# Two-layer forward pass: retention with router, then state space with adapters

A Trainium2 kernel in Tile, and a series of changes to it. Each change is traced through the code, then its result is given.

The kernel runs a retention layer, a routed feed-forward, a state-space layer and low-rank adapters over 1024 tokens, kept as two halves of four 128-token tiles. Python loops walk units of heads in software-pipelined steps (`STEP1`, `STEP3` and their `SIDE` variants), so that one unit's scores and products are interleaved with the next unit's projections. TensorE multiplies F32R high and low parts into PSUM tags `x`, `o`, `g` (two buffers each) and `t`, `y` (one each); ScalarE makes the high parts and the `Exp`, `Ln` and `Silu` calls, VectorE subtracts to get the low parts (GpSimd does so for the streamed weights), and GpSimd masks and adds. Weights stream through two `raw` buffers and are split in list order. Data dependencies, slot releases per tag, manual edges around activation-table loads and a few `keep_in_program_order` marks order the work.

## The inputs

The reference program's inputs, by name, type and shape:

~~~text
L0_attn_hidden_states: float32 [4, 256, 512]
L0_attn_Wq: float32 [4096, 512]
L0_attn_Wk: float32 [1024, 512]
L0_attn_Wv: float32 [1024, 512]
L0_attn_Wo: float32 [512, 4096]
L0_attn_Wg: float32 [4096, 512]
L0_attn_Win: float32 [32, 512]
L0_attn_dt_bias: float32 [32]
L0_attn_A_log_bias: float32 [32]
L0_attn_gnorm_w: float32 [128]
L0_ffn_router_weight: float32 [64, 512]
L0_ffn_router_bias: float32 [64]
L0_ffn_expert_bias: float32 [64, 512]
L1_attn_in_proj_w: float32 [18560, 512]
L1_attn_conv_w: float32 [10240, 1, 4]
L1_attn_conv_b: float32 [10240]
L1_attn_dt_bias: float32 [128]
L1_attn_A_log: float32 [128]
L1_attn_D: float32 [128]
L1_attn_norm_w: float32 [8192]
L1_attn_out_proj_w: float32 [512, 8192]
L1_ffn_A: float32 [64, 16, 512]
L1_ffn_B: float32 [64, 512, 16]
L1_ffn_Wr: float32 [64, 512]
~~~

## The kernel

This version passes the check below. Parts that the changes do not touch are left out, as marked.

~~~python
from contextlib import ExitStack
from itertools import islice
import numpy as np
import concourse.bass as bass
import concourse.tile as tile
from concourse import mybir
from concourse.masks import make_identity
from concourse._compat import with_exitstack
F32 = mybir.dt.float32
F32R = mybir.dt.float32r
AF = mybir.ActivationFunctionType
ALU = mybir.AluOpType
AX = mybir.AxisListType
PSUM = bass.MemoryType.PSUM
P = 128
NB, SEQ, HID = 4, 256, 512
NT = NB * SEQ // P
KC = HID // P
HT = NT // 2
FREE = HT * P
EPS = 1e-5
GONE = -30000.0
YB = 3
LONE1, FIRST3, LONE3 = 3, 1, 2
PUMP = 1
AHEAD = 0
BANK1, BANK3 = "o", "x"
LATE = (0, 3)
STEP1 = "K S0 W T S1 S2 W G0 G1 K C K P U A0 K W P A1 T P P Q0 N0 W W N1 Q1 T T W K D F".split()
SIDE1 = "S0 W G0 T P K C W W P P W S1 K G1 S2 U P A0 N0 A1 P Q0 T W T F W N1 K Q1 T T D W W".split()
STEP3 = "W T0 M0 B I0 W I1 T1 O0 G0 W W O1 W M1 W P O2 W W G1 P W O3 D0 D1 W W".split()
SIDE3 = "T0 I0 I1 M0 P B P P O0 W O1 G0 T1 G1 W W P M1 O2 O3 W P W P D0 D1 E E".split()
def mid(ap, n):
    return ap.unsqueeze(1).to_broadcast([ap.shape[0], n, ap.shape[1]])
def last(ap, n):
    return ap.unsqueeze(2).to_broadcast([ap.shape[0], ap.shape[1], n])
class Ctx:
    pass
def constants(k, tc, pool):
    nc = tc.nc
    k.ident = pool.tile([P, P], F32, name="ident")
    make_identity(nc, k.ident)
    k.upper = pool.tile([P, P], F32, name="upper")
# ... lines 44 to 48 left out
    k.lower = pool.tile([P, P], F32, name="lower")
# ... lines 50 to 54 left out
    k.ones = pool.tile([P, 1], F32, name="ones")
    nc.gpsimd.memset(k.ones, 1.0)
    k.mean = pool.tile([P, P], F32R, name="mean")
    nc.vector.tensor_scalar(k.mean, k.ident, 0.0, 1.0 / P, ALU.mult, ALU.add)
    k.eps = pool.tile([P, 1], F32, name="eps")
    nc.gpsimd.memset(k.eps, EPS)
    k.neghalf = pool.tile([P, 4], F32, name="neghalf")
    nc.gpsimd.memset(k.neghalf, -0.5)
def moments(k, tc, t, tag):
    nc = tc.nc
    stats = k.small([P, 6], f"stats_{tag}_{t}", "ln_stats")
    nc.vector.bn_stats(stats, k.x[t])
    mv = k.small([P, 2], f"mv_{tag}_{t}", "ln_mv", 6)
    nc.vector.bn_aggr(mv, stats)
    rstd = k.small([P, 1], f"rstd_{tag}_{t}", "ln_rstd", 6)
    nc.gpsimd.tensor_scalar_add(rstd, mv[:, 1:2], EPS)
    nc.gpsimd.tensor_tensor(rstd, rstd, k.neghalf[:, 0:1], ALU.pow)
    return mv[:, 0:1], rstd
def centre(k, tc, t, of, tag, into="xn"):
    bufs = 1 if into == "xn" else 2
    xn = k.wk.tile([P, HID], F32, tag=into, name=f"xn_{tag}_{t}", bufs=bufs)
    tc.nc.vector.tensor_scalar(xn, k.x[t], *of, ALU.subtract, ALU.mult)
    return xn
def turned(k, tc, xn, name):
    ps = k.psum.tile([P, KC, P], F32, tag=k.bank, name=f"ps_{name}")
    for c in range(KC):
        tc.nc.tensor.transpose(ps[:, c, :], xn[:, c * P:(c + 1) * P], k.ident)
    return ps
def normalize(k, tc, half, tag, into=("xn",)):
    nc = tc.nc
    tiles = [HT * half + at for at in range(HT)]
    of = [moments(k, tc, t, tag) for t in tiles]
    ahead = len(into)
    xns = [centre(k, tc, tiles[at], of[at], tag, into[at]) for at in range(ahead)]
    yield
    for at, t in enumerate(tiles):
        xn = xns[at]
        ps = turned(k, tc, xn, f"xn_{tag}_{t}")
        hi, lo = (part[:, :, at * P:at * P + P] for part in k.xs[half])
        nc.scalar.copy(hi, ps)
        nc.vector.tensor_tensor(lo, ps, hi.bitcast(F32), ALU.subtract)
        if at + ahead < HT:
            xns.append(centre(k, tc, tiles[at + ahead], of[at + ahead], tag, into[at % ahead]))
        yield
def split(k, tc, w, name, tag, late=False):
    nc = tc.nc
    n = w.shape[1]
    bufs = 3 if tag == "w" else 2
    hi = k.wp.tile([P, 2, HID], F32R, tag=tag + "h", name=f"{name}_h", bufs=bufs)[:, 0:n, :]
    lo = k.wp.tile([P, 2, HID], F32R, tag=tag + "l", name=f"{name}_l", bufs=bufs)[:, 0:n, :]
    high = nc.scalar.copy(hi, w)
    if late:
        tc.keep_in_program_order(high)
    nc.gpsimd.tensor_tensor(lo, w, hi.bitcast(F32), ALU.subtract)
    return hi, lo
class Weights:
    def __init__(self, k, tc):
        self.k, self.tc = k, tc
        self.all, self.at, self.due = [], 0, -1
    def add(self, src, name, tag):
        n = len(self.all)
        one = Ctx()
        one.src, one.name, one.tag, one.raw = src, name, tag, None
        self.all.append(one)
        def parts():
            self.until(n)
            return one.parts
        parts.n = n
        return parts
    def load(self, n):
        if n < len(self.all) and self.all[n].raw is None:
            one = self.all[n]
            one.raw = self.k.wp.tile([P, 2, HID], F32, tag="raw", name=f"raw_{one.name}")
            self.tc.nc.sync.dma_start(one.raw, one.src)
    def until(self, n):
        while self.at <= n:
            one = self.all[self.at]
            self.load(self.at)
            one.parts = split(self.k, self.tc, one.raw, one.name, one.tag, self.at in LATE)
            one.raw = one
            self.at += 1
            self.load(self.at)
            self.load(self.at + 1)
    def step(self):
        if self.at <= self.due:
            self.until(self.at)
def chunk(w, n):
    return [part[:, n, :].rearrange("p (c m) -> p c m", c=KC) for part in w]
def proj(k, tc, w, half, name, tag="x"):
    bufs = 1 if tag in "ty" else 2
    ps = k.psum.tile([P, FREE], F32, tag=tag, name=f"ps_{name}", bufs=bufs)
    x = k.xs[half]
    terms = [(w[0], x[0]), (w[0], x[1]), (w[1], x[0])]
    for c in range(KC):
        for n, (a, b) in enumerate(terms):
            tc.nc.tensor.matmul(
                ps, a[:, c, :], b[:, c, :], start=(c == 0 and n == 0), stop=(c == KC - 1 and n == 2)
            )
    return ps
def steps_of(k, tc, half, w, n, bias, amp, top, dt, start, cum, tag, spare, weigh=False, into="xn"):
    nc = tc.nc
    ps = proj(k, tc, w, half, f"dt{tag}_{half}", k.bank)
    room = k.wk.tile([P, FREE], F32, tag=into, name=f"room{tag}_{half}", bufs=1 if into == "xn" else 2)
# ... lines 158 to 160 left out
    ps = k.psum.tile([P, HT, n], F32, tag=k.bank, name=f"ps_v{tag}_{half}")
# ... lines 162 to 165 left out
    spare = k.wk.tile([P, FREE], F32, tag=spare, name=f"e{tag}_{half}", bufs=4)
# ... lines 167 to 188 left out
    ps = k.psum.tile([n, HT, P], F32, tag=k.bank, name=f"ps_cum{tag}_{half}")
# ... lines 190 to 198 left out
    ps = k.psum.tile([P, 2, 2, n], F32, tag=k.bank, name=f"ps_in{tag}_{half}")
# ... lines 200 to 207 left out
    ps = k.psum.tile([P, 2, n], F32, tag=k.bank, name=f"ps_tail{tag}_{half}")
    nc.tensor.matmul(ps, k.lower, al[:, 0::2, :], start=True, stop=True)
    if weigh:
        nc.vector.tensor_scalar_max(e, dt, 1.2e-38)
        k.act(e, e, AF.Ln)
        nc.vector.tensor_tensor(across, ps, e[:, :, 0, :], ALU.add)
        nc.vector.tensor_tensor(within, within, e, ALU.add)
    else:
        nc.vector.tensor_copy(across, ps)
    yield
def exponents(k, tc, cum, start, name):
    nc = tc.nc
    gb = k.wk.tile([P, 2, 4, P], F32, tag="gb", name=f"gb_{name}")
    nc.sync.dma_start(
        gb.rearrange("p z q l -> p z (q l)"),
        cum.rearrange("z h f -> z (h f)").partition_broadcast(P),
    )
    m = k.wk.tile([P, 3, 4, P], F32, tag="m", name=f"m_{name}")
    for blk, engine in enumerate((nc.vector, nc.gpsimd, nc.gpsimd)):
        at = start[:, blk].rearrange("p h b -> p (h b)")
        engine.tensor_tensor(m[:, blk], gb[:, min(blk, 1)], last(at, P), ALU.add)
    causal = m[:, 0:2].rearrange("p z q l -> p (z q) l")
    nc.gpsimd.affine_select(
        out=causal, in_=causal, compare_op=ALU.is_ge, fill=GONE, base=0,
        pattern=[[0, 8], [1, P]], channel_multiplier=-1,
    )
    k.act(m, m, AF.Exp)
    return m
def retention(k, tc, io, arrive, begun, done, tail):
    nc = tc.nc
    NH, NG = 32, 8
    with ExitStack() as st:
        only = st.enter_context(tc.tile_pool(name="s1", bufs=2))
        dram = st.enter_context(tc.tile_pool(name="s1d", bufs=1, space=bass.MemoryType.DRAM))
# ... lines 242 to 246 left out
        qs = k.wk.tile([P, 2, 2, FREE], F32R, tag="big", name="qs")
        cum = [dram.tile([2, NH, FREE // 2], F32, name=f"cum1_{half}") for half in range(2)]
# ... lines 249 to 253 left out
        win = k.wk.tile([P, KC, P], F32, tag="yh", name="win", bufs=YB)
# ... lines 255 to 258 left out
        wd = [k.wk.tile([P, KC, P], F32R, tag="yl", name=f"win_{part}", bufs=YB) for part in "hl"]
        nc.scalar.copy(wd[0], win)
        nc.vector.tensor_tensor(wd[1], win, wd[0].bitcast(F32), ALU.subtract)
        def steps(half):
            dt = k.small([P, 2, 2, NH], f"dt1_{half}", "lg", 1)
            yield from steps_of(
                k, tc, half, wd, NH, bias, amp, None, dt, start[:, half], cum[half], "1", "y", True,
                "gb",
            )
        def rope(ps, hi, lo, name):
            ps = ps.rearrange("p (b s) -> p b s", b=2)
            t1 = k.wk.tile([P, 2, SEQ], F32, tag="cv", name=f"r1_{name}")
            one = nc.vector.tensor_tensor(t1, ps, mid(cos, 2), ALU.mult)
            if name == "k_0_0":
                tc.keep_in_program_order(one)
            t2 = k.wk.tile([P, 2, SEQ], F32, tag="xd", name=f"r2_{name}")
            nc.vector.tensor_tensor(t2[0:64], ps[64:128], mid(sin[64:128], 2), ALU.mult)
            nc.vector.tensor_tensor(t2[64:128], ps[0:64], mid(sin[0:64], 2), ALU.mult)
            nc.gpsimd.tensor_tensor(t1, t1, t2, ALU.add)
            t1 = t1.rearrange("p b s -> p (b s)")
            nc.scalar.copy(hi, t1)
            nc.vector.tensor_tensor(lo, t1, hi.bitcast(F32), ALU.subtract)
        def keys(g, half, w):
            nm = f"{g}_{half}"
            kk = [k.wk.tile([P, FREE], F32R, tag="a", name=f"k{part}_{nm}", bufs=4) for part in "hl"]
            rope(proj(k, tc, chunk(w, 0), half, f"k_{nm}"), *kk, f"k_{nm}")
            yield
            vT = k.wk.tile([P, FREE], F32, tag="sq", name=f"vT_{nm}", bufs=1)
            nc.scalar.copy(vT, proj(k, tc, chunk(w, 1), half, f"v_{nm}"))
            ps = k.psum.tile([P, HT, P], F32, tag="x", name=f"ps_vt_{nm}")
            for t in range(HT):
                nc.tensor.transpose(ps[:, t, :], vT[:, t * P:t * P + P], k.ident)
            v = k.wk.tile([P, HT, P], F32, tag="sg", name=f"v_{nm}", bufs=4)
            nc.scalar.copy(v, ps)
            kv[half] = kk, v
            yield
        def decays(u):
            hs = slice(u.h0, u.h0 + 2)
            u.m = exponents(k, tc, cum[u.half][:, hs, :], start[:, u.half, :, hs], f"1_{u.name}")
        def queries(u, w, h):
            nm = f"q_{u.name}_{h}"
            rope(proj(k, tc, chunk(w, h), u.half, nm), qs[:, 0, h, :], qs[:, 1, h, :], nm)
        def gates(u, w, h, bank="x"):
            nc.scalar.copy(
                u.sg[:, h, :], proj(k, tc, chunk(w, h), u.half, f"g1_{u.name}_{h}", bank)
            )
        def scores(u, blk, tag):
            kh, kl = u.kk
            zj, zi = ((0, 0), (1, 1), (0, 1))[blk]
            ps = k.psum.tile([P, 4, P], F32, tag=tag, name=f"ps_sc_{u.name}_{blk}", bufs=1)
            for b in range(2):
                aj = slice((2 * b + zj) * P, (2 * b + zj) * P + P)
                ai = slice((2 * b + zi) * P, (2 * b + zi) * P + P)
                for i, (a, q) in enumerate(((kh, 0), (kh, 1), (kl, 0))):
                    nc.tensor.matmul(
                        ps[:, b::2, :], a[:, aj], qs[:, q, :, ai], start=(i == 0), stop=(i == 2)
                    )
            m = u.m[:, blk]
            nc.vector.tensor_tensor(m, m, ps, ALU.mult)
        def attend(u, z):
            blocks = (((0, 0),), ((0, 2), (1, 1)))[z]
            nm = f"{u.name}_{z}"
            ps = k.psum.tile([P, 4, P], F32, tag="g", name=f"ps_y1_{nm}")
            for b in range(2):
                for i, (zj, blk) in enumerate(blocks):
                    nc.tensor.matmul(
                        ps[:, b::2, :], u.v[:, 2 * b + zj, :], u.m[:, blk, b::2, :],
                        start=(i == 0), stop=(i == len(blocks) - 1),
                    )
            u.ps_y[z] = ps
        def square(u, z):
            nm = f"{u.name}_{z}"
            ps = u.ps_y[z]
            sq = only.tile([P, 4, P], F32, tag="sq", name=f"sq1_{nm}", bufs=1)
            sh, sl = u.sq[z] = [
                k.wk.tile([P, 4, P], F32R, tag="sqs", name=f"s{part}1_{nm}") for part in "hl"
            ]
            nc.scalar.activation(sq, ps, AF.Square)
            nc.scalar.activation(sh, ps, AF.Square)
            nc.vector.tensor_tensor(sl, sq, sh.bitcast(F32), ALU.subtract)
            sg = u.sg.rearrange("p h (b z l) -> p z (h b) l", b=2, z=2)[:, z]
            nc.vector.tensor_tensor(sg, sg, ps, ALU.mult)
        def norm(u, z, tag):
            nm = f"{u.name}_{z}"
            sh, sl = u.sq[z]
            ps_m = k.psum.tile([P, 4, P], F32, tag=tag, name=f"ps_m1_{nm}", bufs=1)
            nc.tensor.matmul(ps_m, k.mean, sh, start=True, stop=False)
            nc.tensor.matmul(ps_m, k.mean, sl, start=False, stop=True)
            r = only.tile([P, 4, P], F32, tag="rms", name=f"rms1_{nm}")
            k.act(r, ps_m, AF.Ln, bias=k.eps)
            k.act(r, r, AF.Exp, scale=-0.5)
            sg = u.sg.rearrange("p h (b z l) -> p z (h b) l", b=2, z=2)[:, z]
            nc.vector.scalar_tensor_tensor(r, r, gnorm, sg, ALU.mult, ALU.mult)
            hi = k.wk.tile([P, 4, P], F32R, tag="y", name=f"yh1_{nm}", bufs=4)
            lo = k.wk.tile([P, 4, P], F32R, tag="y", name=f"yl1_{nm}", bufs=4)
            nc.scalar.copy(hi, r)
            nc.vector.tensor_tensor(lo, r, hi.bitcast(F32), ALU.subtract)
            u.y[z] = hi, lo
        def finish(u, z):
            wh, wl = u.w.o()
            yh, yl = u.y[z]
            for b in range(2):
                t = HT * u.half + 2 * b + z
                ps = k.psum.tile([P, HID], F32, tag="o", name=f"ps_o1_{u.name}_{z}{b}")
# ... lines 363 to 372 left out
        for gs in [[g] for g in range(NG - LONE1)] + [range(NG - LONE1, NG)]:
            unit = [(g, hp, half) for g in gs for hp in range(2) for half in range(2)]
            if len(gs) > 1 or gs[0] == NG - 1:
                unit.sort(key=lambda one: one[2])
            for g, hp, half in unit:
                u = Ctx()
                u.g, u.hp, u.half, u.h0, u.name = g, hp, half, 4 * g + 2 * hp, f"{g}_{hp}_{half}"
                u.ps_y, u.sq, u.y = {}, {}, {}
                units.append(u)
        before = None
        gnorm = k.small([P, 1], "gnorm")
        add = k.weights.add
        for u in units:
            if before is not None and (before.g, before.hp) == (u.g, u.hp):
                u.w = before.w
            else:
                u.w = w = Ctx()
                if u.hp == 0:
                    w.kv = add(io["L0_kv"][u.g], f"wkv_{u.name}", "w")
                w.q = add(io["L0_attn_Wq"][u.g, u.hp], f"wq_{u.name}", "w")
                w.g = add(io["L0_attn_Wg"][u.g, u.hp], f"wg_{u.name}", "w")
                w.o = add(io["L0_attn_Wo"][u.g, u.hp], f"wo1_{u.name}", "wo")
            before = u
        k.weights.load(0)
        nc.sync.dma_start(cos, io["cos"])
        nc.sync.dma_start(sin, io["sin"])
        nc.sync.dma_start(gnorm, io["L0_attn_gnorm_w"])
        k.weights.load(1)
        for i in range(-1, len(units) + 1):
            before, u, after = (
                units[j] if 0 <= j < len(units) else None for j in (i - 1, i, i + 1)
            )
            first = after is not None and all(one.half != after.half for one in units[0:i + 1])
            new = iter(())
            k.bank = "x"
# ... lines 408 to 428 left out
            def ready():
                for _ in new:
                    pass
                after.kk, after.v = kv[after.half]
                decays(after)
            def close():
                finish(before, 1)
                if all(one.half != before.half for one in units[i:]):
                    done(before.half)
            def gate(u, h):
                if h == 0:
                    u.sg = only.tile([P, 2, FREE], F32, tag="sg", name=f"sg1_{u.name}", bufs=1)
                gates(u, u.w.g(), h, "x" if i >= 0 else "g")
            def silu():
                k.act(u.sg, u.sg, AF.Silu)
            def value(z):
                attend(u, z)
                square(u, z)
            k.bank = BANK1
            step = dict(
                S=lambda z: scores(u, z, "tyt"[z]), G=lambda h: i and gate(u, h), U=silu, A=value,
                N=lambda z: norm(u, z, "yt"[z]), F=lambda: finish(u, 0), C=close,
                Q=lambda h: queries(after, after.w.q(), h),
                K=lambda: next(new, None), D=ready, P=k.pump, T=lambda: k.pump(1, True),
                W=k.weights.step,
# ... lines 454 to 469 left out
def router(k, tc, io):
    nc = tc.nc
    NE = 64
# ... lines 473 to 478 left out
    def route(half):
# ... lines 480 to 484 left out
        for at in range(HT + 1):
            if at:
                ps = k.psum.tile([P, NE], F32, tag=k.bank, name=f"ps_lg2_{tiles[at - 1]}")
# ... lines 488 to 493 left out
            if at < HT:
                tag, bufs = ("y", 4) if half else ("xd", 2)
                xT = k.wk.tile([P, KC, P], F32, tag=tag, name=f"xT_{tiles[at]}", bufs=bufs)
# ... lines 497 to 516 left out
        ps = k.psum.tile([NE, HT, P], F32, tag=k.bank, name=f"ps_t2_{half}")
        for at in range(HT):
            nc.tensor.transpose(ps[:, at, :], lg[:, at, :], k.ident)
        wT = k.wk.tile([P, HT, P], F32, tag="xd", name=f"wT2_{half}")[0:NE]
        nc.scalar.copy(wT, ps)
        yield
        for at, t in enumerate(tiles):
# ... lines 524 to 527 left out
            ps = k.psum.tile([P, HID], F32, tag=k.bank, name=f"ps_o2_{t}")
# ... lines 529 to 532 left out
def state_space(k, tc, io):
    nc = tc.nc
    NH, NG, D = 128, 8, 64
    NC = 8
    TAPS = 4
    BS, CS = 64, 72
    cw = k.const.tile([P, 80, TAPS], F32, name="cw")
    nc.sync.dma_start(cw, io["L1_attn_conv_w"])
    cb = k.const.tile([P, 80], F32, name="cb")
    nc.sync.dma_start(cb, io["L1_attn_conv_b"])
    skip = k.const.tile([P, 64], F32, name="skip")
    nc.sync.dma_start(skip, io["L1_attn_D"])
    nw = k.const.tile([P, 64], F32, name="nw")
    nc.sync.dma_start(nw, io["L1_attn_norm_w"])
    bias = k.const.tile([NH, 1], F32, name="dtb3")
    nc.sync.dma_start(bias, io["L1_attn_dt_bias"])
    amp = k.const.tile([P, NH], F32, name="amp3")
    nc.sync.dma_start(amp, io["L1_attn_A_log"].partition_broadcast(P))
    dt, start, ready = {}, {}, set()
    cum = [k.dram.tile([2, NH, FREE // 2], F32, name=f"cum3_{half}") for half in range(2)]
    own = Ctx()
    def prepare(half):
# ... lines 555 to 558 left out
        raw = k.wk.tile([P, 1, FREE], F32, tag="xn", name=f"raw_wdt_{half}", bufs=1)
# ... lines 560 to 563 left out
        def room(size, name):
            if half == 0:
                return k.const.tile([P, size], F32, name=f"{name}3_0")
            return own.only.tile([P, size], F32, name=f"{name}3_1")
# ... lines 568 to 575 left out
    def conv(ps, out, ch):
        acc = k.wk.tile([P, 2, SEQ], F32, tag="cv", name=f"conv_{k.n}")
        k.n += 1
        ps = ps.rearrange("p (b s) -> p b s", b=2)
        nc.scalar.activation(acc, ps, AF.Copy, scale=cw[:, ch, TAPS - 1:TAPS])
        for j in range(1, TAPS):
            nc.vector.scalar_tensor_tensor(
                acc[:, :, j:], ps[:, :, :SEQ - j], cw[:, ch, TAPS - 1 - j:TAPS - j],
                acc[:, :, j:], ALU.mult, ALU.add,
            )
        k.act(out, acc.rearrange("p b s -> p (b s)"), AF.Silu, bias=cb[:, ch:ch + 1])
    def group(p):
        g, half = p.g, p.half
        bc = [
            k.wk.tile([P, FREE], F32, tag="y", name=f"bc_{g}_{half}_{n}", bufs=4) for n in range(2)
        ]
        for n, first in enumerate((BS, CS)):
            conv(proj(k, tc, chunk(p.w.bc(), n), half, f"bc_{g}_{half}_{n}"), bc[n], first + g)
        s = own.only.tile([P, 3, 2, P], F32, tag="cb", name=f"cb_{g}_{half}", bufs=2)
        for b in range(2):
            ps = k.psum.tile([P, 3, P], F32, tag="x", name=f"ps_cb_{g}_{half}_{b}")
            for n, (zs, zl) in enumerate(((0, 0), (1, 1), (0, 1))):
                fs, fl = (2 * b + zs) * P, (2 * b + zl) * P
                nc.tensor.matmul(
                    ps[:, n, :], bc[0][:, fs:fs + P], bc[1][:, fl:fl + P],
                    start=True, stop=True,
                )
            nc.scalar.copy(s[:, :, b, :], ps)
        cbs[g, half] = s
    def decays(p, n):
        hs = slice(2 * (p.ch + n), 2 * (p.ch + n) + 2)
        m = p.e.pop(n, None) or exponents(
            k, tc, cum[p.half][:, hs, :], start[p.half][:, :, hs], f"{p.name}_{n}"
        )
        mh = m.rearrange("p z (h b) l -> p z h (b l)", h=2)
        nc.vector.tensor_tensor(
            mh, mh, cbs[p.g, p.half].rearrange("p z b l -> p z (b l)").unsqueeze(2)
            .to_broadcast([P, 3, 2, 2 * P]), ALU.mult,
        )
        p.m.append(m)
    def inputs(p, n):
        xs = k.wk.tile([P, FREE], F32, tag="a", name=f"xs_{p.name}_{n}", bufs=4)
        conv(proj(k, tc, chunk(p.w.x(), n), p.half, f"x_{p.name}_{n}"), xs, p.ch + n)
        p.xs.append(xs)
    def gate(p, n):
        sg = k.wk.tile([P, FREE], F32, tag="sg", name=f"sg_{p.name}_{n}", bufs=4)
        k.act(sg, proj(k, tc, chunk(p.w.g(), n), p.half, f"g_{p.name}_{n}", "g"), AF.Silu)
        p.sg.append(sg)
    def turn(p, n):
        nm, ch, xs = f"{p.name}_{n}", p.ch + n, p.xs[n]
        ps = k.psum.tile([P, HT, P], F32, tag="t", name=f"ps_t_{nm}", bufs=1)
        for t in range(HT):
            nc.tensor.transpose(ps[:, t, :], xs[:, t * P:t * P + P], k.ident)
        xd = k.wk.tile([P, HT, 2, D], F32, tag="xd", name=f"xd_{nm}")
        nc.vector.tensor_tensor(
            xd, ps.rearrange("p t (h d) -> p t h d", h=2),
            dt[p.half][:, :, 2 * ch:2 * ch + 2].unsqueeze(3)
            .to_broadcast([P, HT, 2, D]), ALU.mult,
        )
        p.xd.append(xd)
    def mixer(p, n):
        nm, ch, xs, m, xd = f"{p.name}_{n}", p.ch + n, p.xs[n], p.m[n], p.xd[n]
        ps_y = k.psum.tile([P, HT, P], F32, tag="y", name=f"ps_y_{nm}", bufs=1)
        for b in range(2):
            for z, terms in ((0, ((0, 0),)), (1, ((0, 2), (1, 1)))):
                for i, (zs, blk) in enumerate(terms):
                    for h in range(2):
                        nc.tensor.matmul(
                            ps_y[h * D:h * D + D, 2 * b + z, :],
                            xd[:, 2 * b + zs, h, :], m[:, blk, 2 * h + b, :],
                            start=(i == 0), stop=(i == len(terms) - 1),
                        )
        nc.vector.scalar_tensor_tensor(
            xs, xs, skip[:, ch:ch + 1], ps_y.rearrange("p t l -> p (t l)"),
            ALU.mult, ALU.add,
        )
        nc.gpsimd.tensor_tensor(xs, xs, p.sg[n], ALU.mult)
        yh = k.wk.tile([P, FREE], F32R, tag="yh", name=f"yh_{nm}", bufs=YB)
        yl = k.wk.tile([P, FREE], F32R, tag="yl", name=f"yl_{nm}", bufs=YB)
        w = nw[:, ch:ch + 1]
        nc.scalar.activation(yh, xs, AF.Copy, scale=w)
        nc.vector.scalar_tensor_tensor(yl, xs, w, yh.bitcast(F32), ALU.mult, ALU.subtract)
        p.y.append((yh, yl))
        if p.cp == 0 and n == 0:
            sqs[p.g, p.half] = k.wk.tile([P, FREE], F32, tag="sqs", name=f"sqs_{nm}")
            nc.scalar.activation(sqs[p.g, p.half], xs, AF.Square)
        else:
            sq = k.wk.tile([P, FREE], F32, tag="sq", name=f"sq3_{nm}", bufs=1)
            nc.scalar.activation(sq, xs, AF.Square)
            total = sqs[p.g, p.half]
            nc.gpsimd.tensor_tensor(total, total, sq, ALU.add)
    def scale(p):
        ps = k.psum.tile([P, HT], F32, tag="t", name=f"ps_m3_{p.name}", bufs=1)
        for t in range(HT):
            nc.tensor.matmul(
                ps[:, t:t + 1], sqs[p.g, p.half][:, t * P:t * P + P], k.ones,
                start=True, stop=True,
            )
        p.r = k.small([P, HT], f"r3_{p.name}", "r")
        nc.vector.tensor_scalar(p.r, ps, 1.0 / (NC * P), EPS, ALU.mult, ALU.add)
        nc.gpsimd.tensor_tensor(p.r, p.r, k.neghalf, ALU.pow)
    def output(p, t):
        if p.cp == 0 and t == 0:
            acc[p.g, p.half] = k.wk.tile([P, HT, HID], F32, tag="big", name=f"acc_{p.name}")
        if p.cp == NC // 2 - 1 and t == 0:
            scale(p)
        ps = k.psum.tile([P, HID], F32, tag="o", name=f"ps_o3_{p.name}_{t}")
# ... lines 683 to 704 left out
    for together in order:
        pair = [(*divmod(n, NC // 2), half) for half in range(2) for n in together]
        for g, cp, half in pair:
            p = Ctx()
            p.g, p.cp, p.half, p.ch, p.name = g, cp, half, NC * g + 2 * cp, f"{g}_{cp}_{half}"
            p.e, p.m, p.xs, p.sg, p.xd, p.y = {}, [], [], [], [], []
            if pairs and (pairs[-1].g, pairs[-1].cp) == (g, cp):
                p.w = pairs[-1].w
            else:
                p.w = w = Ctx()
                if cp == 0:
                    w.bc = add(io["L1_attn_in_bc"][g], f"wbc_{p.name}", "w")
                w.x = add(io["L1_attn_in_x"][g, cp], f"wx_{p.name}", "w")
                w.g = add(io["L1_attn_in_gate"][g, cp], f"wg_{p.name}", "w")
                w.o = add(io["L1_attn_out_proj_w"][g, cp], f"wo_{p.name}", "wo")
            pairs.append(p)
    def run(done):
        with tc.tile_pool(name="s3", bufs=1, reuse_waits="tile") as own.only:
            for i in range(-1, len(pairs) + 1):
                k.bank = BANK3
                before, p, after = (
                    pairs[j] if 0 <= j < len(pairs) else None for j in (i - 1, i, i + 1)
                )
                if i + 2 < len(pairs):
                    k.weights.due = pairs[i + 2].w.g.n
                else:
                    k.weights.due = len(k.weights.all) - 1
                if after is not None and after.half not in ready:
                    k.pump(1000, True)
                def shared():
                    if after.cp == 0:
                        group(after)
                def put(t):
                    output(before, t)
                    if t == HT - 1 and all(one.half != before.half for one in pairs[i:]):
                        done(before.half)
                step = dict(
                    B=shared, I=lambda n: inputs(after, n), G=lambda n: gate(after, n),
                    D=lambda n: decays(after, n), T=lambda n: turn(p, n), M=lambda n: mixer(p, n),
                    O=put, W=k.weights.step, P=k.pump, E=lambda: k.pump(1, True),
                )
                for one in SIDE3 if k.side else STEP3:
                    who = {"T": p, "M": p, "O": before, "P": k, "E": k, "W": k}.get(one[0], after)
                    if who is not None and (i >= 0 or not AHEAD or one[0] not in "IG"):
                        step[one[0]](*(int(n) for n in one[1:]))
    def ahead(i):
        p = pairs[0]
        assert 0 in ready
        n = i % 2
        if i < 2:
            inputs(p, n)
        elif i < 4:
            gate(p, n)
        else:
            hs = slice(2 * (p.ch + n), 2 * (p.ch + n) + 2)
            p.e[n] = exponents(k, tc, cum[0][:, hs, :], start[0][:, :, hs], f"{p.name}_{n}")
    return ahead, prepare, run
def adapters(k, tc, io, out):
    nc = tc.nc
    NE, R = 64, 16
    NC = NE * R // P
    GONE = -3.0e38
    gates = [k.dram.tile([NE, FREE], F32, name=f"gates_{half}") for half in range(2)]
    own = Ctx()
    own.raw = []
    own.wa = [
        k.weights.add(io["L1_ffn_A"][:, c:c + 2, :], f"wa_{c}", "w" if c < 6 else "wo")
        for c in range(0, NC, 2)
    ]
    def prepare(half):
        if half == 0:
            parts = k.wk.tile([P, 2, KC, P], F32R, tag="big", name="wr4_parts")
            own.wr = parts[:, 0], parts[:, 1]
            wr = k.wk.tile([P, KC, P], F32, tag="xd", name="wr4")
# ... lines 779 to 786 left out
        lgT = k.wk.tile([P, FREE], F32, tag="xd", name=f"lgT_{half}")[0:NE, :]
        nc.scalar.copy(lgT, ps[0:NE, :])
        yield True
        ps = k.psum.tile([P, HT, NE], F32, tag=k.bank, name=f"ps_lgt4_{half}")
# ... lines 791 to 813 left out
        ps = k.psum.tile([NE, HT, P], F32, tag=k.bank, name=f"ps_t4_{half}")
        for at in range(HT):
            nc.tensor.transpose(ps[:, at, :], lg[:, at, :], k.ident)
        gT = k.wk.tile([P, FREE], F32, tag="xd", name=f"gT_{half}")[0:NE, :]
# ... lines 818 to 823 left out
    def first(c):
        ps = proj(k, tc, chunk(own.wa[c // 2](), c % 2), 0, f"h4_0_{c}", "g")
        tag = "a" if c < 2 else "sg" if c < 4 else "y"
        own.raw.append(k.wk.tile([P, FREE], F32, tag=tag, name=f"raw4_{c}", bufs=4))
        nc.scalar.copy(own.raw[c], ps)
    def second():
        wide = k.wk.tile([P, 3, FREE], F32R, tag="m", name="wb_2h"), k.wk.tile([P, 3, FREE], F32R, tag="m", name="wb_2l")
        third = [part[:, 0:2, :] for part in wide]
        fourth = [
            k.wk.tile([P, 2, HID], F32R, tag="gb", name=f"wb_3{part}") for part in "hl"
        ]
        both = [k.wk.tile([P, 2, 2, HID], F32R, tag="big", name=f"wb_{n}") for n in range(2)]
        own.wb = [third, fourth] + [(part[:, 0], part[:, 1]) for part in both]
        for c, (hi, lo) in enumerate(own.wb):
            raw = k.wp.tile([P, 2, HID], F32, tag="raw", name=f"raw_wb_{c}")
# ... lines 839 to 841 left out
    def run():
        def room(tag, name):
            bufs = dict(a=4, sg=4, y=4, yh=YB, yl=YB)[tag]
            return k.wk.tile([P, FREE], F32R, tag=tag, name=name, bufs=bufs)
        while len(k.side) > 1:
            k.pump(1, True)
        second()
        def hidden(half):
            hid = []
            for c in range(NC):
                tag = ("cv", "sqs")[c % 2]
                gate = k.wk.tile([P, FREE], F32, tag=tag, name=f"gate_{half}_{c}")
                nc.sync.dma_start(
                    gate, gates[half][8 * c:8 * c + 8, :].unsqueeze(1).to_broadcast([8, R, FREE])
                )
                if half == 0:
                    ps = own.raw[c]
                else:
                    ps = proj(
                        k, tc, chunk(own.wa[c // 2](), c % 2), half, f"h4_{half}_{c}", "gtgy"[c % 4]
                    )
                nc.vector.tensor_tensor(gate, gate, ps, ALU.mult)
                tags = ("yh", "yl") if c < 3 else ("y", "y") if c == 7 else (("a", "a"), ("sg", "sg"))[(c + 1) % 2]
                hi, lo = (
                    room(tag, f"hid_{half}_{c}_{part}") for tag, part in zip(tags, "hl")
                )
                nc.scalar.copy(hi, gate)
                nc.vector.tensor_tensor(lo, gate, hi.bitcast(F32), ALU.subtract)
                hid.append((hi, lo))
            return hid
        for half in range(2):
            hid = hidden(half)
            if half == 0:
                k.pump(1000, True)
            for at in range(HT):
                t = HT * half + at
                cols = slice(at * P, at * P + P)
                ps = k.psum.tile([P, HID], F32, tag="o", name=f"ps_o4_{t}")
                i = 0
                for c in range(NC):
                    for h, w in ((0, 0), (0, 1), (1, 0)):
                        nc.tensor.matmul(
                            ps, hid[c][h][:, cols], own.wb[c // 2][w][:, c % 2, :],
                            start=(i == 0), stop=(i == 3 * NC - 1),
                        )
                        i += 1
                nc.vector.tensor_add(k.x[t], k.x[t], ps)
                nc.sync.dma_start(out[t * P:(t + 1) * P, :], k.x[t])
    return prepare, run
@with_exitstack
def tile_two_layers(ctx: ExitStack, tc: tile.TileContext, io: dict, out: bass.AP):
    nc = tc.nc
    k = Ctx()
    k.tables, k.table = ([], []), None
    def behind(ins):
        for before in k.tables[0]:
            tc.add_manual_dep(
                ins.ins, before.ins.name,
                mybir.DependencyInfo(
                    mybir.DependencyClass.NoSync, mybir.DependencyReason.DATA
                ),
                reason="few table loads",
            )
        k.tables[1].append(ins)
    def act(out, in_, func, bias=0.0, scale=1.0):
        table = "silu_and_others" if func == AF.Silu else "natural_log_exp_and_others"
        if table != k.table:
            k.tables, k.table = (k.tables[1], []), table
            load = nc.scalar.preload_act_table_set(table)
            behind(load)
            k.tables = [load], []
        behind(nc.scalar.activation(out, in_, func, bias=bias, scale=scale))
    def small(shape, name, tag=None, bufs=None):
        pool = k.const if tag is None else k.smalls
        return pool.tile(shape, F32, name=name, **({} if tag is None else {"tag": tag, "bufs": bufs}))
    k.side, k.needs = [], None
    def pump(steps=1, table=False):
        while k.side and steps and (table or not k.needs):
            k.needs = next(k.side[0], k)
            if k.needs is k:
                k.side.pop(0)
                k.needs = None
            else:
                steps -= 1
    k.act, k.small, k.pump = act, small, pump
    k.n = 0
    k.const = ctx.enter_context(tc.tile_pool(name="const", bufs=1))
    k.smalls = ctx.enter_context(tc.tile_pool(name="smalls", bufs=3))
    k.dram = ctx.enter_context(tc.tile_pool(name="dram", bufs=1, space=bass.MemoryType.DRAM))
    k.psum = ctx.enter_context(tc.tile_pool(name="psum", bufs=2, space=PSUM))
    k.x = [k.const.tile([P, HID], F32, name=f"x_{t}") for t in range(NT)]
    def arrive(half):
        for t in range(HT * half, HT * half + HT):
            nc.sync.dma_start(k.x[t], io["L0_attn_hidden_states"][t * P:(t + 1) * P, :])
    k.xs = [
        [k.const.tile([P, KC, 2 * SEQ], F32R, name=f"xs_{h}_{part}") for part in ("hi", "lo")]
# ... lines 938 to 940 left out
    k.wp = ctx.enter_context(tc.tile_pool(name="weights", bufs=2))
    k.weights = Weights(k, tc)
    with tc.tile_pool(name="work", bufs=2) as k.wk:
        k.room = k.wk.tile([P, 8 * SEQ], F32, tag="big", name="room")
        of = Ctx()
        def begun():
            of.route = router(k, tc, io)
            of.ahead3, of.prepare3, of.run3 = state_space(k, tc, io)
            of.prepare4, of.run4 = adapters(k, tc, io, out)
        def done1(half):
            k.side += [of.route(half), of.prepare3(half)]
        def done3(half):
            k.side.append(of.prepare4(half))
# ... lines 954 to 957 left out
    def kxm(w):
        m = w.shape[0]
        return w.reshape(m, KC, P).transpose(2, 1, 0)
    def chunks(w):
        return w.reshape(-1, P, KC, P).transpose(0, 3, 2, 1).reshape(-1, P, HID)
    def paired(w):
        return w.reshape(8, -1, 2, P, HID).transpose(0, 1, 3, 2, 4)
    def both(a, b):
        return np.stack([a, b], axis=2)
# ... lines 967 to 1000 left out
def kernel(**inputs):
# ... lines 1002 to 1005 left out
    for name, a in layouts({n: np.asarray(v) for n, v in inputs.items()}).items():
        arrays[f"in_{name}_dram"] = a
        io[name] = nc.dram_tensor(
            f"in_{name}_dram", a.shape, mybir.dt.from_np(a.dtype), kind="ExternalInput"
        ).ap()
    out = nc.dram_tensor("out_0_dram", (NB * SEQ, HID), F32, kind="ExternalOutput").ap()
# ... lines 1012 to 1016 left out
~~~

## The check

Each version is built for the chip and then run in the instruction-level simulator with its race detector on. The run must end, and the outputs must be finite and agree with the reference within bounds. A version can fail by a data race (a PSUM bank conflict among them), a semaphore race, a deadlock, NaN or inf, wrong values, a read of memory that it has not written, or a refusal by the build. The simulator fills memory that was never written with NaN and refuses most reads of bytes that still belong to an earlier tile. Tile gives a tile its slot at its first write; tiles of one tag take their slots in the order in which the code first writes them, while other ready work may be reordered; a deadlock over slots is found when the kernel is built.

## Change 1, to the kernel above

~~~diff
--- before.py
+++ after.py
@@ -19,7 +19,7 @@
 HT = NT // 2
 FREE = HT * P
 EPS = 1e-5
-GONE = -30000.0
+NEVER = -3.0e38
 YB = 3
 LONE1, FIRST3, LONE3 = 3, 1, 2
 PUMP = 1
@@ -223,15 +223,17 @@
         cum.rearrange("z h f -> z (h f)").partition_broadcast(P),
     )
     m = k.wk.tile([P, 3, 4, P], F32, tag="m", name=f"m_{name}")
-    for blk, engine in enumerate((nc.vector, nc.gpsimd, nc.gpsimd)):
-        at = start[:, blk].rearrange("p h b -> p (h b)")
-        engine.tensor_tensor(m[:, blk], gb[:, min(blk, 1)], last(at, P), ALU.add)
-    causal = m[:, 0:2].rearrange("p z q l -> p (z q) l")
     nc.gpsimd.affine_select(
-        out=causal, in_=causal, compare_op=ALU.is_ge, fill=GONE, base=0,
-        pattern=[[0, 8], [1, P]], channel_multiplier=-1,
+        out=m[:, 0:2].rearrange("p z q l -> p (z q) l"), in_=gb.rearrange("p z q l -> p (z q) l"),
+        compare_op=ALU.is_ge, fill=NEVER, base=0, pattern=[[0, 8], [1, P]], channel_multiplier=-1,
     )
-    k.act(m, m, AF.Exp)
+    for blk in range(3):
+        for q in range(4):
+            to = m[:, blk, q, :]
+            k.act(
+                to, to if blk < 2 else gb[:, 1, q, :], AF.Exp,
+                bias=start[:, blk, q // 2, q % 2:q % 2 + 1],
+            )
     return m
 def retention(k, tc, io, arrive, begun, done, tail):
     nc = tc.nc
@@ -288,8 +290,12 @@
             ps = k.psum.tile([P, HT, P], F32, tag="x", name=f"ps_vt_{nm}")
             for t in range(HT):
                 nc.tensor.transpose(ps[:, t, :], vT[:, t * P:t * P + P], k.ident)
-            v = k.wk.tile([P, HT, P], F32, tag="sg", name=f"v_{nm}", bufs=4)
-            nc.scalar.copy(v, ps)
+            v = [
+                k.wk.tile([P, HT, P], F32R, tag="sg", name=f"v{part}_{nm}", bufs=4)
+                for part in "hl"
+            ]
+            nc.scalar.copy(v[0], ps)
+            nc.vector.tensor_tensor(v[1], ps, v[0].bitcast(F32), ALU.subtract)
             kv[half] = kk, v
             yield
         def decays(u):
@@ -315,15 +321,26 @@
                     )
             m = u.m[:, blk]
             nc.vector.tensor_tensor(m, m, ps, ALU.mult)
+            hi = k.wk.tile([P, 4, P], F32R, tag="yh", name=f"mh_{u.name}_{blk}", bufs=YB)
+            lo = k.wk.tile([P, 4, P], F32R, tag="yl", name=f"ml_{u.name}_{blk}", bufs=YB)
+            nc.scalar.copy(hi, m)
+            nc.vector.tensor_tensor(lo, m, hi.bitcast(F32), ALU.subtract)
+            u.parts[blk] = hi, lo
         def attend(u, z):
+            vh, vl = u.v
             blocks = (((0, 0),), ((0, 2), (1, 1)))[z]
             nm = f"{u.name}_{z}"
             ps = k.psum.tile([P, 4, P], F32, tag="g", name=f"ps_y1_{nm}")
             for b in range(2):
-                for i, (zj, blk) in enumerate(blocks):
+                terms = []
+                for zj, blk in blocks:
+                    mh, ml = u.parts[blk]
+                    t = 2 * b + zj
+                    terms += [(vh, mh, t), (vh, ml, t), (vl, mh, t)]
+                for i, (a, m, t) in enumerate(terms):
                     nc.tensor.matmul(
-                        ps[:, b::2, :], u.v[:, 2 * b + zj, :], u.m[:, blk, b::2, :],
-                        start=(i == 0), stop=(i == len(blocks) - 1),
+                        ps[:, b::2, :], a[:, t, :], m[:, b::2, :],
+                        start=(i == 0), stop=(i == len(terms) - 1),
                     )
             u.ps_y[z] = ps
         def square(u, z):
@@ -377,7 +394,7 @@
             for g, hp, half in unit:
                 u = Ctx()
                 u.g, u.hp, u.half, u.h0, u.name = g, hp, half, 4 * g + 2 * hp, f"{g}_{hp}_{half}"
-                u.ps_y, u.sq, u.y = {}, {}, {}
+                u.parts, u.ps_y, u.sq, u.y, u.r = {}, {}, {}, {}, {}
                 units.append(u)
         before = None
         gnorm = k.small([P, 1], "gnorm")
~~~

The change adds `start` through the `Exp` bias after masking `gb` with `NEVER`, and splits retention's values and decayed scores into high and low F32R parts for `attend`. Two things are to be checked: whether the `yl` slots held by `wd` come free for the three `ml` tiles of a unit without a circular wait, and whether masked entries of `m` still become zero after the bias is added.

`wd` takes two of the `YB` = 3 `yl` slots, and its last readers are the `proj` matmuls that open `steps_of` for half 1. At `i` = 0 `ready` drains `new`, and its `decays(after)` reads `cum[1]`, so those matmuls are traced before `F` in `STEP1`. In the same step unit 0 writes three `ml` tiles. The first takes the third slot, which `A0` releases, since `attend(u, 0)` reads only `parts[0]`; blocks 1 and 2 together need a slot from `wd`.

Only `attend` reads `ml`. The score matmuls and the product into `m` do not, so the wait holds back unit 0's `A1` and what follows it. The awaited matmuls read `wd` and `xs[1]`, neither made from unit 0's attention, and that attention first needs the PSUM tag `BANK1` = `o` in `F`, so no circle closes. The doubled `v` tiles fill the four `sg` slots; each later pair follows one whose last `attend` is traced in an earlier step.

`affine_select` writes -3.0e38 wherever l < p in blocks 0 and 1. The Trainium skill's page "ScalarE: Activation LUTs" applies the bias in one fp32 multiply-add before the lookup and maps −Inf to 0 for `Exp`. A log decay beside 3.0e38 leaves the sum there, so `Exp` gives 0, and both parts of the product are 0.

Verdict: it passes the check.

Result: the version passed the check.

## Change 2, on top of change 1

~~~diff
--- before.py
+++ after.py
@@ -215,25 +215,25 @@
     else:
         nc.vector.tensor_copy(across, ps)
     yield
-def exponents(k, tc, cum, start, name):
+def exponents(k, tc, cum, start, name, causal):
     nc = tc.nc
     gb = k.wk.tile([P, 2, 4, P], F32, tag="gb", name=f"gb_{name}")
     nc.sync.dma_start(
         gb.rearrange("p z q l -> p z (q l)"),
         cum.rearrange("z h f -> z (h f)").partition_broadcast(P),
     )
-    m = k.wk.tile([P, 3, 4, P], F32, tag="m", name=f"m_{name}")
-    nc.gpsimd.affine_select(
-        out=m[:, 0:2].rearrange("p z q l -> p (z q) l"), in_=gb.rearrange("p z q l -> p (z q) l"),
-        compare_op=ALU.is_ge, fill=NEVER, base=0, pattern=[[0, 8], [1, P]], channel_multiplier=-1,
-    )
+    m = k.wk.tile([P, 3, 4, P] if causal else [P, 2, 3, 2, P], F32, tag="m", name=f"m_{name}")
+    if causal:
+        nc.gpsimd.affine_select(
+            out=m[:, 0:2].rearrange("p z q l -> p (z q) l"), in_=gb.rearrange("p z q l -> p (z q) l"),
+            compare_op=ALU.is_ge, fill=NEVER, base=0, pattern=[[0, 8], [1, P]], channel_multiplier=-1,
+        )
     for blk in range(3):
         for q in range(4):
-            to = m[:, blk, q, :]
-            k.act(
-                to, to if blk < 2 else gb[:, 1, q, :], AF.Exp,
-                bias=start[:, blk, q // 2, q % 2:q % 2 + 1],
-            )
+            h, b = divmod(q, 2)
+            to = m[:, blk, q, :] if causal else m[:, h, blk, b, :]
+            src = to if causal and blk < 2 else gb[:, min(blk, 1), q, :]
+            k.act(to, src, AF.Exp, bias=start[:, blk, h, b:b + 1])
     return m
 def retention(k, tc, io, arrive, begun, done, tail):
     nc = tc.nc
@@ -300,7 +300,7 @@
             yield
         def decays(u):
             hs = slice(u.h0, u.h0 + 2)
-            u.m = exponents(k, tc, cum[u.half][:, hs, :], start[:, u.half, :, hs], f"1_{u.name}")
+            u.m = exponents(k, tc, cum[u.half][:, hs, :], start[:, u.half, :, hs], f"1_{u.name}", True)
         def queries(u, w, h):
             nm = f"q_{u.name}_{h}"
             rope(proj(k, tc, chunk(w, h), u.half, nm), qs[:, 0, h, :], qs[:, 1, h, :], nm)
@@ -622,12 +622,12 @@
     def decays(p, n):
         hs = slice(2 * (p.ch + n), 2 * (p.ch + n) + 2)
         m = p.e.pop(n, None) or exponents(
-            k, tc, cum[p.half][:, hs, :], start[p.half][:, :, hs], f"{p.name}_{n}"
+            k, tc, cum[p.half][:, hs, :], start[p.half][:, :, hs], f"{p.name}_{n}", False
         )
-        mh = m.rearrange("p z (h b) l -> p z h (b l)", h=2)
-        nc.vector.tensor_tensor(
-            mh, mh, cbs[p.g, p.half].rearrange("p z b l -> p z (b l)").unsqueeze(2)
-            .to_broadcast([P, 3, 2, 2 * P]), ALU.mult,
+        mh = m.rearrange("p h z b l -> p h (z b l)")
+        nc.vector.scalar_tensor_tensor(
+            mh, mh, 1.0, mid(cbs[p.g, p.half].rearrange("p z b l -> p (z b l)"), 2),
+            ALU.min, ALU.mult,
         )
         p.m.append(m)
     def inputs(p, n):
@@ -659,7 +659,7 @@
                     for h in range(2):
                         nc.tensor.matmul(
                             ps_y[h * D:h * D + D, 2 * b + z, :],
-                            xd[:, 2 * b + zs, h, :], m[:, blk, 2 * h + b, :],
+                            xd[:, 2 * b + zs, h, :], m[:, h, blk, b, :],
                             start=(i == 0), stop=(i == len(terms) - 1),
                         )
         nc.vector.scalar_tensor_tensor(
@@ -774,7 +774,7 @@
             gate(p, n)
         else:
             hs = slice(2 * (p.ch + n), 2 * (p.ch + n) + 2)
-            p.e[n] = exponents(k, tc, cum[0][:, hs, :], start[0][:, :, hs], f"{p.name}_{n}")
+            p.e[n] = exponents(k, tc, cum[0][:, hs, :], start[0][:, :, hs], f"{p.name}_{n}", False)
     return ahead, prepare, run
 def adapters(k, tc, io, out):
     nc = tc.nc
~~~

The change skips `affine_select` in `exponents` for the state-space layer, stores its `m` head-first, and multiplies `m`, clamped at 1.0, by `cbs` in one instruction. Two things are to be checked: whether the new axes of `m` agree across `exponents`, `cbs` and the matmuls of `mixer`, and whether entries of blocks 0 and 1 with target before source are zero when `mixer` reads them.

`divmod(q, 2)` yields h and b, and the state-space write goes to `m[:, h, blk, b, :]`. `decays` flattens z, b and l into 768 elements behind h; `cbs` flattens in the same order, and `mid` repeats it for both h. `mixer` reads `m[:, h, blk, b, :]`. The axes agree.

With `causal` False no line masks anything: `src` is `gb[:, min(blk, 1), q, :]`, and `group` copies `ps` into `s` whole. The exponent adds a target term from `gb` to a source term from `start`, so a target before its source gets the reciprocal of the valid decay between the two. Fp32 `Exp` overflows above 88.7. A diagonal block spans 128 positions, so 0.7 of log decay per position reaches that, and no printed line bounds the rates from `L1_attn_A_log`. ScalarE can thus write +inf into `m` from `gb` of the first pair; `ALU.min` runs on VectorE only afterwards.

A second fault follows: finite non-causal entries become 1.0 times `cbs`, not zero, so `mixer` adds future sources, on a chip too. That shows only in the outputs, after the infinite `Exp` results.

Verdict: it produces NaN or inf.

Result: the version produced NaN or inf.

~~~text
NonfiniteError: dt.float32@gb_0_0_0_0_9036_set:[[1024, 128], [1, 128]]_acted has 1856 nonfinite elements, 11.328125%
~~~

## Change 3, on top of change 1

~~~diff
--- before.py
+++ after.py
@@ -875,7 +875,7 @@
                     ps = own.raw[c]
                 else:
                     ps = proj(
-                        k, tc, chunk(own.wa[c // 2](), c % 2), half, f"h4_{half}_{c}", "gtgy"[c % 4]
+                        k, tc, chunk(own.wa[c // 2](), c % 2), half, f"h4_{half}_{c}", "gy"[c % 2]
                     )
                 nc.vector.tensor_tensor(gate, gate, ps, ALU.mult)
                 tags = ("yh", "yl") if c < 3 else ("y", "y") if c == 7 else (("a", "a"), ("sg", "sg"))[(c + 1) % 2]
@@ -910,15 +910,15 @@
     nc = tc.nc
     k = Ctx()
     k.tables, k.table = ([], []), None
+    def order(ins, before, reason):
+        tc.add_manual_dep(
+            ins.ins, before.ins.name,
+            mybir.DependencyInfo(mybir.DependencyClass.NoSync, mybir.DependencyReason.DATA),
+            reason=reason,
+        )
     def behind(ins):
         for before in k.tables[0]:
-            tc.add_manual_dep(
-                ins.ins, before.ins.name,
-                mybir.DependencyInfo(
-                    mybir.DependencyClass.NoSync, mybir.DependencyReason.DATA
-                ),
-                reason="few table loads",
-            )
+            order(ins, before, "few table loads")
         k.tables[1].append(ins)
     def act(out, in_, func, bias=0.0, scale=1.0):
         table = "silu_and_others" if func == AF.Silu else "natural_log_exp_and_others"
@@ -940,7 +940,7 @@
                 k.needs = None
             else:
                 steps -= 1
-    k.act, k.small, k.pump = act, small, pump
+    k.act, k.small, k.pump, k.behind = act, small, pump, order
     k.n = 0
     k.const = ctx.enter_context(tc.tile_pool(name="const", bufs=1))
     k.smalls = ctx.enter_context(tc.tile_pool(name="smalls", bufs=3))
~~~

The change makes `hidden` alternate its second-half projections between PSUM tags `g` and `y`, dropping `t`, and factors the manual dependency into `order`, also exported as `k.behind`. Two things are to be checked: whether the single `y` buffer is released by the multiply into `gate` before each later `proj` needs it, and whether `behind` still adds the same edges around each table load.

`proj` gives `y` one buffer and `g` two, and `scores`, `norm` and `mixer` also ask for `y` with `bufs=1`. In half 1, `c` = 1, 3, 5 and 7 now use `y`. Each tile gets 12 matmuls and has one reader, `nc.vector.tensor_tensor(gate, gate, ps, ALU.mult)`, traced before the next `proj`. That multiply waits for its matmuls and for the DMA into `gate`.

The gates of odd `c` share two `sqs` buffers, so `c` = 5 waits until the gate of `c` = 1 has been split into `hi` and `lo`. Those take slots of half 0's `hid`, released by the `ps_o4_` matmuls traced before `hidden(1)`. Each wait points to earlier code, so the single `y` buffer comes free for 3, 5 and 7 in turn.

`order` passes `ins.ins`, `before.ins.name`, `NoSync`, `DATA` and the same reason string. `behind` still loops over `k.tables[0]` and appends to `k.tables[1]`, and `act` still calls the local `behind`. A load therefore follows every activation made through `act` since the previous load, and later ones made through `act` follow it. No printed line reads `k.behind`.

Verdict: it passes the check.

Result: the version passed the check.
